# A change to a kernel

A Trainium2 kernel in raw Bass. Each change is traced through the code before it is run; then its result is given, and at the end why.

## The inputs

From the reference program:

~~~python
kernel_name = 'mk_perceiver_d1_seqx_r4_3e5853'
~~~

The reference program's inputs, by name, type and shape:

~~~text
x: float32 [16, 64, 256]
ctx_1024: float32 [16, 256, 256]
mask_BxS2_bk0: bool [16, 256]
L0_xattn_Wq: float32 [256, 256]
L0_xattn_Wkv: float32 [256, 512]
L0_xattn_Wproj: float32 [256, 256]
L0_xattn_bproj: float32 [256]
L0_attn_norm_w: float32 [256]
L0_attn_norm_b: float32 [256]
L0_attn_in_proj_w: float32 [1024, 256]
L0_attn_conv_w: float32 [512, 1, 4]
L0_attn_conv_b: float32 [512]
L0_attn_x_proj_w: float32 [33, 512]
L0_attn_dt_w: float32 [512, 1]
L0_attn_dt_b: float32 [512]
L0_attn_A_log: float32 [512, 16]
L0_attn_D_skip: float32 [512]
L0_attn_out_proj_w: float32 [256, 512]
L0_ffn_w_gate: float32 [1024, 256]
L0_ffn_w_up: float32 [1024, 256]
L0_ffn_w_down: float32 [256, 1024]
~~~

## The kernel

This version passes the check below. Parts that the changes do not touch are left out, as marked.

~~~python
from contextlib import ExitStack
import concourse.bass as bass
from concourse import mybir
ALU = mybir.AluOpType
ACT = mybir.ActivationFunctionType
AX = mybir.AxisListType.X
F32 = mybir.dt.float32
BF16 = mybir.dt.bfloat16
U8 = mybir.dt.uint8
P = 128
B, L, D = 16, 64, 256
LK = 256
H, HD = 16, 16
KD = D // P
NT = B * L // P
# ... lines 16 to 24 left out
EPS = 1e-5
# ... lines 26 to 45 left out
NT_ACT = 3
PE, ACTE, DVE, POOL, SP = "tensor", "scalar", "vector", "pool", "sync"
# ... lines 48 to 72 left out
def build(nc, x, ctx_t, mask, wq, wkv, wproj, bproj, vecs, cons, win, wall, wout, wg, wu, wd, out):
    with ExitStack() as ctx:
        def sb(name, shape, dt=F32):
            return ctx.enter_context(nc.sbuf_tensor(name, shape, dt))
        from_one = {e: [] for e in (PE, ACTE, DVE, POOL, SP)}
        def sem(name, by=None):
            s = ctx.enter_context(nc.semaphore(name))
            if by is not None:
                from_one[by].append(s)
            return s
# ... lines 83 to 86 left out
        eps = sb("eps", [P, 1])
        neg_half = sb("neg_half", [P, 1])
        resid = sb("resid", [P, NT, D])
# ... lines 90 to 114 left out
        dtb = sb("dtb", [P, TG])
        bounce = nc.dram_tensor("bounce", (NG, NROWS, TG), F32).ap()
        bt = sb("bt", [P, GT, NH, HN])
        wgq = sb("wgq", [P, KD, FI], BF16)
        wuq = sb("wuq", [P, KD, FI], BF16)
        wdq = sb("wdq", [P, NFI, D], BF16)
        wsum = sb("wsum", [P, 6])
        wmean = sb("wmean", [P, 3])
        wpart = sb("wpart", [P, 6])
        winv = sb("winv", [P, 3])
        both = sb("both", [P, 27648])
        def first_use(at, n):
            return both[:, at:at + n]
        q2 = first_use(0, 1024).rearrange("p (a k b r q) -> p a k b r q", a=2, k=KD, b=2, r=2)
        sm = first_use(3072, 4096).rearrange("p (a n) -> p a n", a=UNITS)
        kt_sb = first_use(7168, 2048).rearrange("p (a k n) -> p a k n", a=2, k=KD)
        v_sb = first_use(9216, 2048).rearrange("p (a b k d) -> p a b k d", a=2, b=2, k=2)
        ctx_sb = first_use(11264, 2048).rearrange("p (a k n) -> p a k n", a=2, k=KD)
        maskf = first_use(13312, 1024).rearrange("p (a n) -> p a n", a=2)
        pt_sb = [first_use(*x).rearrange("p (u a q) -> p u a q", u=4, a=4) for x in ((1024, 2048), (14336, 2048))]
        wraw = [first_use(16384 + 2048 * n, 2048) for n in range(3)]
        wkv_sb = first_use(22528, 1024).rearrange("p (k n) -> p k n", k=KD)
        wq_sb = first_use(23552, 512).rearrange("p (k n) -> p k n", k=KD)
        mask_sb = first_use(24064, 1024).bitcast(U8)
        xn1 = first_use(25088, 256)
        xn1t = first_use(25344, 256).rearrange("p (k t) -> p k t", k=KD)
        wproj_sb = first_use(25600, 512).rearrange("p (k n) -> p k n", k=KD)
        bproj_sb = first_use(26112, 256)
        da = [both[:, 4096 * k:4096 * (k + 1)] for k in range(2)]
        cb = both[:, 8192:16384].rearrange("p (h t n) -> p h t n", h=NH, t=GT)
        bd = both[:, 16384:18432].rearrange("p (h t n) -> p h t n", h=NH, t=GT)
        h_sb = both[:, 18432:22528].rearrange("p (k n) -> p k n", k=RING_H)
        g_sb = both[:, 22528:26624].rearrange("p (k n) -> p k n", k=RING_G)
        ut = both[:, 26624:27648].rearrange("p (i t d) -> p i t d", i=2, t=GT)
        f_h = [xnt[:, 0, D * k:D * (k + 1)] for k in range(2)]
        f_hi = [xnt[:, 1, D * k:D * (k + 1)] for k in range(2)]
        f_hqb = [dtb[:, P * k:P * (k + 1)].bitcast(BF16) for k in range(2)]
        f_hqtb = [dtb[:, P * (2 + k):P * (3 + k)].bitcast(BF16).rearrange("p (k t) -> p k t", k=KD)
                  for k in range(2)]
        f_s = [sb(f"f_s{t}", [P, 16]) for t in range(NT)]
        f_sg = [xc[:, 2 * k:2 * k + 2].rearrange("p a t -> p (a t)") for k in range(2)]
        f_gu = [zst[:, 0, 2 * k:2 * k + 2].rearrange("p a t -> p (a t)") for k in range(2)]
        f_gi = [delta[:, 2 * k:2 * k + 2].rearrange("p a t -> p (a t)") for k in range(2)]
        f_gqb = [both[:, 16384 + 512 * k:16896 + 512 * k].bitcast(BF16) for k in range(2)]
        f_gqtb = [both[:, 17408 + 512 * k:17920 + 512 * k].bitcast(BF16).rearrange("p (k t) -> p k t", k=NFI)
                  for k in range(2)]
        f_o = [y1, z]
# ... lines 162 to 167 stand in the diff
        def half_of(w, n):
            return w[:, HALF_W * n:HALF_W * (n + 1)]
        wscratch = delta[:, 0:4].rearrange("p c t -> p (c t)")
        ps = ctx.enter_context(nc.psum_tensor("ps", [P, 8 * 512], F32))
        def bank(k, n=1):
            return ps[:, 512 * k:512 * (k + n)]
        def pairs_of_scores(tile, u):
            return tile.last() or tile.t == NT - 2 and u >= 5
        def pt_bank(tile, u):
            return bank(2 + u % 2 if pairs_of_scores(tile, u) else 5 + 2 * (u % 2))
        def score_bank(tile, u):
            return bank(u % 2 if tile.last() else u % 4)
        def x1t_bank(tile):
            return 7 if tile.first() else 6
        def x3t_bank(tile):
            return SPARE_BANK if tile.last() else 0 if tile.t == NT - 2 else 6
        def proj_bank(tile):
            return bank(4)[:, 0:D]
        def inflow_bank(hu):
            return INFLOW_BANKS[hu % 3]
        def kv_bank(tile, odd):
            return bank(5 if tile.first() and odd else 6)
        o_ps = bank(4)
        o_view = o_ps.rearrange("p (g r q) -> p g r q", g=4, r=2)
        loaded_kv, loaded_first = sem("loaded_kv"), sem("loaded_first")
        loaded_mask, loaded_x = sem("loaded_mask"), sem("loaded_x")
        loaded = sem("loaded")
        loaded2 = sem("loaded2")
        wraw_loaded = sem("wraw_loaded")
        ctx_loaded = [sem("ctx_loaded0"), sem("ctx_loaded1")]
        passed = sem("passed")
        consts = sem("consts")
        ln_stats = [sem(f"ln_stats{n}", DVE) for n in range(3)]
        ln_mv = [sem(f"ln_mv{n}", DVE) for n in range(3)]
        ln_ve = [sem(f"ln_ve{n}", POOL) for n in range(3)]
        ln_rstd = [sem(f"ln_rstd{n}", POOL) for n in range(3)]
        ln_out = [sem(f"ln_out{n}", DVE) for n in range(3)]
        xb_ready = sem("xb_ready", POOL)
        x1t_ready, x1t_sb = sem("x1t_ready", PE), sem("x1t_sb", ACTE)
        q_ready, q2_ready = sem("q_ready", PE), sem("q2_ready", DVE)
        k_ready = [sem("k_ready0", PE), sem("k_ready1", PE)]
        k_sb = [sem("k_sb0", ACTE), sem("k_sb1", DVE)]
        v_ready = [sem("v_ready0", PE), sem("v_ready1", PE)]
        v_in_sb = [sem("v_in_sb0", ACTE), sem("v_in_sb1", DVE)]
        maskf_ready = sem("maskf_ready", DVE)
        s_ready = sem("s_ready", PE)
        masked = sem("masked", DVE)
        expd = sem("expd", ACTE)
        rden_ready = sem("rden_ready", DVE)
        normed = sem("normed", POOL)
        pt_ready = sem("pt_ready", PE)
        pt_in_sb = [sem("pt_in_sb0", ACTE), sem("pt_in_sb1", DVE)]
        pv_done = sem("pv_done", PE)
        o_even_ready, att_ready = sem("o_even_ready", DVE), sem("att_ready", DVE)
        proj_ready, y1_ready = sem("proj_ready", PE), sem("y1_ready", DVE)
        resid_ready = sem("resid_ready", POOL)
        x3t_ready, xnt_ready = sem("x3t_ready", PE), sem("xnt_ready", ACTE)
        w_abs, w_sum, w_mean = sem("w_abs", ACTE), sem("w_sum"), sem("w_mean")
        w_inv, w_step = sem("w_inv"), sem("w_step")
        w_scaled, w_clipped = sem("w_scaled"), sem("w_clipped")
        a_exp, a_ready = sem("a_exp"), sem("a_ready")
        inproj_ready, z_sb = sem("inproj_ready", PE), sem("z_sb", ACTE)
        conv_step, xc_ready = sem("conv_step", DVE), sem("xc_ready", ACTE)
        first_tap = sem("first_tap", ACTE)
        z_silu, z_late = sem("z_silu", ACTE), sem("z_late", DVE)
        last_norm = sem("last_norm", POOL)
        pr_ready, bsb_ready = sem("pr_ready", PE), sem("bsb_ready", ACTE)
        bounced, dt_loaded, delta_ready = sem("bounced"), sem("dt_loaded"), sem("delta_ready", ACTE)
        dt_spread = sem("dt_spread", PE)
        bt_ready, bt_sb, bd_ready = sem("bt_ready", PE), sem("bt_sb", DVE), sem("bd_ready", POOL)
        u_ready, xc_staged = sem("u_ready", DVE), sem("xc_staged", ACTE)
        ut_ready = sem("ut_ready", PE)
        ut_dve, ut_act = sem("ut_dve", DVE), sem("ut_act", ACTE)
        c_loaded = [sem(f"c_loaded{n}") for n in range(NH * GT)]
        da_zero, da_ready, da_first = sem("da_zero", POOL), sem("da_ready", ACTE), sem("da_first", ACTE)
        half_in = sem("half_in", PE)
        db_ready, h_ready = sem("db_ready", PE), sem("h_ready", DVE)
# ... lines 245 to 254 stand in the diff
        f_gate, f_up, f_silu = sem("f_gate", PE), sem("f_up", PE), sem("f_silu", ACTE)
        f_max2 = sem("f_max2", DVE)
        f_gu_ready, f_cl2, f_inv2 = sem("f_gu_ready", DVE), sem("f_cl2", DVE), sem("f_inv2", DVE)
        f_a, f_os, f_gi_ready = sem("f_a", DVE), sem("f_os", POOL), sem("f_gi_ready", ACTE)
        f_gq, f_gqt, f_gqt_sb = sem("f_gq", DVE), sem("f_gqt", PE), sem("f_gqt_sb", ACTE)
        f_down, f_out = sem("f_down", PE), sem("f_out", DVE)
        stored = [sem("stored0", SP), sem("stored1", SP)]
        N_FIRST, N_LOADED, N_LOADED2 = 16 * 2, 16 * 5, 16 * 3
        N_CONSTS, N_LATE_CONSTS = 4, 4 + 1 + NC
        def count(n):
            return (max(n, 0) if isinstance(n, int) else n) + 1
        def start(eng, name):
            for s in from_one[name]:
                eng.sem_inc(s, 1)
        def lagged(tile, u, lag, first, fn, only=None):
            v = u - lag
            if v >= UNITS or v < 0 and first:
                return
            if only is None or v % UNITS in only:
                fn(tile if v >= 0 else tile.step(-1), v % UNITS)
        def over_tiles(eng, body):
            for t in range(NT):
                body(Tile(t // 2, t % 2), t == 0, t == NT - 1)
        class Half:
            def __init__(self, hu):
                self.hu, self.g, self.idx = hu, hu // (NC * NH * GT), hu // (NH * GT)
                self.c, self.nh, self.tt = self.idx % NC, hu // GT % NH, hu % GT
                self.slot = hu // GT
                self.block = self.nh * GT + self.tt
        def ring_x(g, c):
            return (g * NC + c) % RING_X
        def ring_d(g, c):
            return (g * NC + c) % RING_D
        def bursts(rounds):
            return (max(rounds, 0) + 1) // 2
        def convolved(g, c):
            return NC * DC + (c + 1) * (DC - 1) if g else (c + 1) * DC
        def weights_scaled(t):
            return (f_sgs, count(t + 1)) if t < NT_ACT else (f_sgs_pool, count(t - NT_ACT + 1))
        def f_turn(k):
            return bank(k)[:, 0:P].bitcast(BF16)
        def f_down_ps(t):
            return bank(3 if t % 2 and t > 2 else 2)[:, 0:D]
        def inner_parts(t):
            if t < NT - 1:
                return [slice(0, FI)]
            return [slice(0, FI // 2), slice(FI // 2, FI)]
# ... lines 302 to 305 left out
        def _(sp):
# ... lines 307 to 317 left out
            sp.dma_start(resid[:, 1:], x[P:].rearrange("(t p) d -> p t d", p=P)).then_inc(loaded, 16)
# ... lines 319 to 817 left out
        def _(act):
            start(act, ACTE)
            act.dma_start(resid[:, 0], x[0:P]).then_inc(loaded_x, 16)
# ... lines 821 to 903 left out
            def silu_xc(g, c):
                act.wait_ge(conv_step, count(convolved(g, c)))
                act.activation(xc[:, ring_x(g, c)], xc[:, ring_x(g, c)], ACT.Silu).then_inc(xc_ready, 1)
# ... lines 907 to 916 left out
            def normal_input(t):
                s = f_s[t]
                act.wait_ge(f_nm, count(t + 1))
                if t == 0:
                    act.wait_ge(inproj_ready, count(NG * 2 * NC))
                act.activation(f_h[t % 2], resid[:, t], ACT.Identity, scale=s[:, C_RS:C_RS + 1],
                               bias=f_nmean[:, t:t + 1]).then_inc(f_xn_act, 1)
            def round_input(t):
                act.wait_ge(f_inv, count(t + 1))
                act.wait_ge(f_hq, count(t - 1))
                act.activation(f_hi[t % 2], f_h[t % 2], ACT.Copy, scale=f_s[t][:, C_INV:C_INV + 1], bias=MAGIC
                               ).then_inc(f_hi_act, 1)
            def silu_gates_of(g, tt, k):
                act.wait_ge(inproj_ready, count(g * 2 * NC + NC + tt + 1))
                act.activation(zst[:, g, tt], bank(k), ACT.Silu).then_inc(z_sb, 1)
            def silu_gates(g, tts=slice(0, GT)):
# ... lines 933 to 935 left out
                act.activation(gates, gates, ACT.Silu).then_inc(z_silu, 1)
# ... lines 937 to 1034 left out
            half_slot(7, 1)
            copy_gates(1, 1, SPARE_BANK)
            stage_xc(4, (z_sb, NC + 2 - 1))
            half_slot(8, 0)
            copy_ut(4, SPARE_BANK)
            half_slot(8, 1)
            copy_gates(1, 2, SPARE_BANK)
            half_slot(9, 0)
            copy_gates(1, 3, SPARE_BANK)
            stage_xc(5, (z_sb, 2 * NC - 1))
            half_slot(9, 1)
            silu_gates(1)
            copy_ut(5, SPARE_BANK)
            slot(10)
            copy_yz(0, 0, SPARE_BANK)
            copy_yz(0, 1, SPARE_BANK)
            stage_xc(6, (yz_sb, 2))
            slot(11)
            copy_ut(6, SPARE_BANK)
            slot(12)
            stage_xc(7, (x2_ready, 2))
            slot(13)
            copy_ut(7, SPARE_BANK)
            normal_input(0)
            copy_yz(0, 2, SPARE_BANK)
            slot(14)
            normal_input(1)
            copy_yz(0, 3, SPARE_BANK)
            round_input(0)
            slot(15)
            round_input(1)
            copy_input(0, SPARE_BANK)
            copy_input(1, SPARE_BANK)
            normal_input(2)
            def silu_gate(t):
                act.wait_ge(f_gate, count(t + 1))
                act.wait_ge(*weights_scaled(t))
                act.wait_ge(f_gu_ready, count(t - 1))
                act.activation(f_sg[t % 2], bank(6, 2), ACT.Silu, scale=f_s[t][:, C_SG:C_SG + 1]).then_inc(f_silu, 1)
            def round_inner(t):
                act.wait_ge(f_a, count(t + 1))
                act.wait_ge(f_gq, count(t - 1))
                for cols in inner_parts(t):
                    act.activation(f_gi[t % 2][:, cols], f_gu[t % 2][:, cols], ACT.Copy,
                                   scale=f_s2[t][:, C_A:C_A + 1], bias=MAGIC).then_inc(f_gi_ready, 1)
            def copy_inner(t):
                act.wait_ge(f_down, count(t - 1))
                for n, cols in enumerate(inner_parts(t)):
# ... lines 1083 to 1088 stand in the diff
            round_input(2)
            act.wait_ge(db_ready, count(NB))
            silu_gate(1)
            round_inner(0)
            copy_input(2, 4)
            copy_yz(1, 0, 2)
            silu_gate(2)
            copy_yz(1, 1, 2)
            round_inner(1)
            round_inner(2)
            copy_input(3, 4)
            copy_yz(1, 2, 2)
            copy_inner(0)
            silu_gate(3)
            copy_yz(1, 3, 2)
            copy_inner(1)
            round_inner(3)
            copy_input(4, 4)
            silu_gate(4)
            copy_inner(2)
            copy_input(5, 4)
            copy_inner(3)
            silu_gate(5)
            round_inner(4)
            copy_input(6, 4)
            silu_gate(6)
            round_inner(5)
            copy_input(7, 4)
            copy_inner(4)
            silu_gate(7)
            round_inner(6)
            copy_inner(5)
            copy_inner(6)
            round_inner(7)
            copy_inner(7)
        @block.vector
        def _(dve):
            start(dve, DVE)
            dve.memset(ones[:], 1.0).then_inc(consts, 1)
            dve.memset(eps[:], EPS).then_inc(consts, 1)
            dve.memset(neg_half[:], -0.5).then_inc(consts, 1)
            dve.memset(bank(4), 0.0).then_inc(consts, 1)
            def ln_first(n, tile, src, src_sem, src_val):
                if src_sem is not None:
                    dve.wait_ge(src_sem, count(src_val))
                dve.wait_ge(ln_mv[n], count(tile.t))
                dve.bn_stats(stats[n][:], src).then_inc(ln_stats[n], 1)
                dve.wait_ge(ln_rstd[n], count(tile.t))
                dve.wait_ge(ln_stats[n], count(tile.t + 1))
                dve.sem_inc(passed, 1)
                dve.bn_aggr(meanvar[n][:], stats[n][:]).then_inc(ln_mv[n], 1)
            def ln_second(n, tile, src, dst):
                dve.wait_ge(ln_rstd[n], count(tile.t + 1))
                dve.tensor_scalar(dst, src, meanvar[n][:, 0:1], rstd[n][:, 0:1], ALU.subtract, ALU.mult
                                  ).then_inc(ln_out[n], 1)
            def x_of(tile):
                return resid[:, bass.ds(tile.t, 1)].rearrange("p a d -> p (a d)")
# ... lines 1146 to 1152 left out
            def copy_queries(tile):
                dve.wait_ge(q_ready, count(tile.t + 1))
                dve.wait_ge(s_ready, count(tile.t * 8 - 8))
                for r in range(2):
                    dve.tensor_scalar(q2[:, tile.par, :, :, r], bank(6)[:, 0:D].rearrange("p (k b q) -> p k b q", k=KD, b=2),
                                      con[:, CON_PAR + r:CON_PAR + r + 1], -QSCALE, ALU.mult, ALU.mult
# ... lines 1159 to 1163 left out
            def make_mask(tile):
                dve.wait_ge(masked, count(tile.t * 16 - 16))
                dve.tensor_scalar(maskf[:, tile.par], mask_sb[:, bass.ds(tile.t * TK, TK)], HUGE, None, ALU.mult
                                  ).then_inc(maskf_ready, 1)
            def mask_scores(tile, u):
# ... lines 1169 to 1172 left out
                dve.sem_inc(passed, 1)
                for q in range(2):
                    dve.tensor_tensor_reduce(sm[:, u, q * LK:(q + 1) * LK], score_bank(tile, u)[:, q * LK:(q + 1) * LK],
                                             maskf[:, tile.par, q * LK:(q + 1) * LK], 1.0, HUGE, ALU.add,
# ... lines 1177 to 1185 left out
            def pick_heads(tile):
                dve.wait_ge(pv_done, count(tile.t * 2 + 2))
                dve.wait_ge(att_ready, count(tile.t))
                dve.tensor_scalar(o_even[:], o_view[:, :, 0], con[:, CON_PAR:CON_PAR + 1], None, ALU.mult
# ... lines 1190 to 1192 left out
                dve.scalar_tensor_tensor(att[:], o_view[:, :, 1], con[:, CON_PAR + 1:CON_PAR + 2], o_even[:],
                                         ALU.mult, ALU.add).then_inc(att_ready, 1)
            def add_proj(tile):
# ... lines 1196 to 1198 left out
                dve.tensor_tensor(y1[:], proj_bank(tile), x_of(tile), ALU.add).then_inc(y1_ready, 1)
# ... lines 1200 to 1207 left out
            def body(tile, first, last):
                nxt, prev = tile.step(1), tile.step(-1)
                for u in range(UNITS):
# ... lines 1211 to 1255 left out
                    if tile.t == W_MEAN and u == 5:
# ... lines 1257 to 1259 left out
                        dve.tensor_reduce(wmean[:], wpart[:].rearrange("p (n h) -> p n h", h=2), AX, ALU.add
                                          ).then_inc(w_mean, 1)
                        dve.wait_ge(w_mean, 2)
                        dve.tensor_scalar(wmean[:], wmean[:], 1.0 / (D * FI), EPS, ALU.mult, ALU.max
# ... lines 1264 to 1273 left out
            def late_constants():
                dve.tensor_copy(identb[:], ident).then_inc(consts, 1)
                for c in range(NC):
                    dve.tensor_scalar(diagd[:, c], ident, vec[:, VEC_D + c:VEC_D + c + 1], None, ALU.mult
                                      ).then_inc(consts, 1)
            def convolve(g, c):
# ... lines 1280 to 1285 left out
                for back in range(g, DC):
                    tap = DC - 1 - back
                    w = vec[:, VEC_CONVW + c * DC + tap:VEC_CONVW + c * DC + tap + 1]
                    if back == 0:
                        dve.tensor_scalar(acc, inner, w, vec[:, VEC_CONVB + c:VEC_CONVB + c + 1], ALU.mult,
                                          ALU.add).then_inc(conv_step, 1)
                    else:
                        if back > g:
                            dve.wait_ge(conv_step, count(convolved(g, c) - DC + back))
                        dve.scalar_tensor_tensor(acc[:, :, back:], inner[:, :, 0:L - back], w, acc[:, :, back:],
                                                 ALU.mult, ALU.add).then_inc(conv_step, 1)
# ... lines 1297 to 1312 left out
            def scan(hu):
# ... lines 1314 to 1321 left out
                else:
                    dve.wait_ge(da_ready, count(HN * (e.slot + 1)))
                dve.wait_ge(g_ready, count(hu - RING_H + 1))
                dve.tensor_tensor_scan(h_sb[:, hu % RING_H], da[e.slot % 2][:, e.tt * HU:(e.tt + 1) * HU],
                                       bank(inflow_bank(hu), 2), 0.0, ALU.mult, ALU.add).then_inc(h_ready, 1)
            def gate(i):
                g, c = i // NC, i % NC
                dve.wait_ge(y_acc, count(NH * GT * (i + 1)))
                dve.wait_ge(z_silu, count(g + 1))
                gates = zst[:, g, :, c * P:(c + 1) * P]
                dve.tensor_tensor(gates, bank(Y_BANK).rearrange("p (t d) -> p t d", t=GT), gates, ALU.mult
                                  ).then_inc(yz_ready, 1)
            def u_of(i):
                g, c = i // NC, i % NC
                dve.wait_ge(delta_ready, count(i + 1))
                dve.wait_ge(xc_ready, count(i + 1))
                dve.wait_ge(ut_ready, count(i - 1))
                if g:
                    dve.wait_ge(xc_staged, count(c + 1))
                x_of_block = bank(SPARE_BANK) if g else xc[:, ring_x(g, c)]
                dve.tensor_tensor(u_sb[:, i % 2], x_of_block, delta[:, ring_d(g, c)], ALU.mult
                                  ).then_inc(u_ready, 1)
            def copy_late_gate():
                dve.wait_ge(inproj_ready, count(NC + 3))
                dve.tensor_copy(zst[:, 0, 2], bank(Y_BANK)).then_inc(z_late, 1)
            def copy_b(g, k):
                dve.wait_ge(bt_ready, count(g + 1))
                if g:
                    dve.wait_ge(bd_ready, count(NH * GT))
                dve.tensor_copy(bt[:].rearrange("p t h n -> p (t h n)"), bank(k)[:, 0:GT * DS]).then_inc(bt_sb, 1)
            def copy_ut(i, k):
                dve.wait_ge(ut_ready, count(i + 1))
                dve.wait_ge(db_ready, count(bursts(NH * GT * (i - 1))))
                dve.tensor_copy(ut[:, i % 2].rearrange("p t d -> p (t d)"), bank(k)
                                ).then_inc(ut_dve, 1)
            def add_scan(g, half):
                dve.wait_ge(resid_ready, count(NT))
                for tt in (2 * half, 2 * half + 1):
                    r = resid[:, g * GT + tt]
                    dve.wait_ge(outproj_ready, count(g * GT + 2 * half + 2))
                    dve.tensor_tensor(r, bank(SPARE_BANK if g == 0 else 3)
                                      [:, tt % 2 * D:(tt % 2 + 1) * D], r, ALU.add).then_inc(x2_ready, 1)
            def input_row(t):
                return resid[:, t]
            def ffn_statistics(t):
                s = f_s[t]
                dve.wait_ge(x2_ready, count(t + 1))
                dve.bn_stats(s[:, C_ST:C_ST + 6], input_row(t)).then_inc(f_st, 1)
# ... lines 1370 to 1375 stand in the diff
                    return s[:, c:c + n]
                if t < NT_ACT:
                    dve.wait_ge(f_xn_act, count(t + 1))
                else:
                    dve.wait_ge(f_xn, count(t - NT_ACT + 1))
                dve.tensor_reduce(col(C_M), f_h[t % 2], AX, ALU.max, apply_absolute_value=True).then_inc(f_max, 1)
                dve.wait_ge(f_max, count(t + 1))
                dve.tensor_scalar(col(C_CL), col(C_M), EPS, 1.0 / 127.0, ALU.max, ALU.mult).then_inc(f_cl, 1)
                dve.wait_ge(f_cl, count(t + 1))
                dve.reciprocal(col(C_INV), col(C_CL)).then_inc(f_inv, 1)
                if t < NT_ACT:
                    dve.tensor_scalar(col(C_SG, 2), wmean[:, 0:2], col(C_CL), None, ALU.mult).then_inc(f_sgs, 1)
            def product(t):
                dve.wait_ge(f_silu, count(t + 1))
                dve.wait_ge(f_up, count(t + 1))
                dve.wait_ge(f_gi_ready, count(t - 1))
                dve.tensor_tensor(f_gu[t % 2], bank(0, 2), f_sg[t % 2], ALU.mult).then_inc(f_gu_ready, 1)
            def largest(t):
                dve.wait_ge(f_gu_ready, count(t + 1))
                dve.tensor_reduce(f_s2[t][:, C_M2:C_M2 + 1], f_gu[t % 2], AX, ALU.max,
                                  apply_absolute_value=True).then_inc(f_max2, 1)
            def inner_scale(t):
                s2, up_scale = f_s2[t], f_s[t][:, C_SU:C_SU + 1]
                def col(c):
                    return s2[:, c:c + 1]
                dve.wait_ge(f_max2, count(t + 1))
                dve.wait_ge(*weights_scaled(t))
                dve.tensor_scalar(col(C_CL2), col(C_M2), up_scale, EPS, ALU.mult, ALU.max).then_inc(f_cl2, 1)
                dve.wait_ge(f_cl2, count(t + 1))
                dve.reciprocal(col(C_INV2), col(C_CL2)).then_inc(f_inv2, 1)
                dve.wait_ge(f_inv2, count(t + 1))
                dve.tensor_scalar(col(C_A), col(C_INV2), up_scale, 127.0, ALU.mult, ALU.mult).then_inc(f_a, 1)
            def inner_to_bf16(t):
                dve.wait_ge(f_gqt, count(t - 1))
                for n, cols in enumerate(inner_parts(t)):
                    dve.wait_ge(f_gi_ready, count(t + 1 + n))
                    dve.tensor_scalar(f_gqb[t % 2][:, cols], f_gi[t % 2][:, cols], MAGIC, 127.0, ALU.subtract, ALU.min
                                      ).then_inc(f_gq, 1)
            def output(t):
                dve.wait_ge(f_down, count(t + 1))
                dve.wait_ge(f_os, count(t + 1))
                dve.wait_ge(stored[t % 2], count(t // 2 * 16))
                dve.scalar_tensor_tensor(f_o[t % 2][:], f_down_ps(t), f_s2[t][:, C_OUT:C_OUT + 1], input_row(t),
                                         ALU.mult, ALU.add).then_inc(f_out, 1)
            pick_heads(t7)
            u_of(0)
            dve.wait_ge(pv_done, count(NT * 2))
            dve.wait_ge(v_ready[1], count(NT))
            dve.wait_ge(q_ready, count(NT))
            copy_b(0, 3)
            copy_ut(0, 6)
            add_proj(t7)
            u_of(1)
            norm_y1(t7)
            copy_ut(1, 1)
            u_of(2)
            for hu in range(NHU):
                scan(hu)
                if hu == 0:
                    copy_late_gate()
                    u_of(3)
                if hu % (NH * GT) == 2 and hu > NH * GT:
                    gate(hu // (NH * GT) - 1)
                if hu in (5, 9, 11, 13):
                    convolve(1, (5, 9, 11, 13).index(hu))
                if hu in (28, 35, 41, 49):
                    u_of(NC + (28, 35, 41, 49).index(hu))
                if hu == 22:
                    copy_b(1, SPARE_BANK)
                if hu == 47:
                    add_scan(0, 0)
                if hu == 59:
                    add_scan(0, 1)
                if hu in (50, 52, 60, 61):
                    ffn_statistics((50, 52, 60, 61).index(hu))
                if hu in (54, 56):
                    input_scale((54, 56).index(hu))
            dve.wait_ge(yzt_ready, count(GT))
            dve.wait_ge(db_ready, count(NB))
            input_scale(2)
# ... lines 1456 to 1461 stand in the diff
            inner_scale(1)
            inner_to_bf16(0)
            input_scale(3)
            product(2)
            largest(2)
            inner_scale(2)
            inner_to_bf16(1)
# ... lines 1469 to 1490 stand in the diff
            largest(5)
            inner_scale(5)
            inner_to_bf16(4)
            product(6)
            largest(6)
            inner_scale(6)
            inner_to_bf16(5)
            output(3)
            product(7)
            inner_to_bf16(6)
            largest(7)
            inner_scale(7)
            output(4)
            output(5)
            inner_to_bf16(7)
            output(6)
            output(7)
        @block.gpsimd
        def _(pool):
            start(pool, POOL)
            def rstds(n, tile):
                pool.wait_ge(ln_mv[n], count(tile.t + 1))
                pool.tensor_tensor(vareps[n][:], meanvar[n][:, 1:2], eps[:], ALU.add).then_inc(ln_ve[n], 1)
                pool.wait_ge(ln_ve[n], count(tile.t + 1))
                pool.wait_ge(ln_out[n], count(tile.t))
                pool.tensor_tensor(rstd[n][:], vareps[n][:], neg_half[:], ALU.pow).then_inc(ln_rstd[n], 1)
            def x_of(tile):
                return resid[:, bass.ds(tile.t, 1)].rearrange("p a d -> p (a d)")
            def add_bias(tile):
                pool.wait_ge(ln_out[0], count(tile.t + 1))
                pool.tensor_tensor(x_of(tile), x_of(tile), bproj_sb[:], ALU.add).then_inc(xb_ready, 1)
            def normalise(tile, u):
                pool.wait_ge(rden_ready, count(tile.t * 8 + (u + 1)))
                pool.sem_inc(passed, 1)
                for q in range(2):
                    s = sm[:, u, q * LK:(q + 1) * LK]
                    pool.tensor_scalar(s, s, rden[:, u, q:q + 1], 1.0, ALU.mult, ALU.mult).then_inc(normed, 1)
            def body(tile, first, last):
                nxt, prev = tile.step(1), tile.step(-1)
                for u in range(UNITS):
                    if u == POOL_RSTD0 and not last:
                        rstds(0, nxt)
                    if u == 2 and first:
                        pool.wait_ge(loaded, N_LOADED)
                        add_bias(tile)
                    if u == POOL_BIAS and not last:
                        add_bias(nxt)
                    if u == POOL_RSTD1 and not first:
                        rstds(1, prev)
                    if u == POOL_RSTD2 + last and not first:
                        rstds(2, prev)
                        pool_resid(prev)
                    normalise(tile, u)
            def pool_resid(tile):
                pool.wait_ge(ln_out[1], count(tile.t + 1))
                pool.tensor_tensor(x_of(tile), y1[:], z[:], ALU.add).then_inc(resid_ready, 1)
            pool.wait_ge(consts, N_CONSTS)
            pool.wait_ge(loaded_x, 16)
            t0 = Tile(0, 0)
            rstds(0, t0)
            over_tiles(pool, body)
            t7 = Tile(0, NT - 1)
            def norm_last_z():
                pool.wait_ge(ln_rstd[2], count(NT))
                pool.wait_ge(x3t_ready, count(NT - 1))
                pool.tensor_scalar(xn3[:], z[:], meanvar[2][:, 0:1], rstd[2][:, 0:1], ALU.subtract, ALU.mult
                                   ).then_inc(last_norm, 1)
            def spread_b(g, nh, tt):
                pool.wait_ge(bt_sb, count(g + 1))
                if g:
                    pool.wait_ge(db_ready, count(bursts((NC - 1) * NH * GT + nh * GT + tt + 1)))
                pool.tensor_tensor(
                    bd[:, nh, tt].rearrange("p (n t) -> p n t", n=HN),
                    con[:, CON_BAND:CON_BAND + QR].unsqueeze(1).broadcast_to([P, HN, QR]),
                    bt[:, tt, nh].unsqueeze(2).broadcast_to([P, HN, QR]),
                    ALU.mult).then_inc(bd_ready, 1)
            def weigh(hu):
                e = Half(hu)
                pool.wait_ge(h_ready, count(hu + 1))
                pool.wait_ge(c_loaded[e.block], 16 * (e.g + 1))
                pool.wait_ge(y_acc, count(hu - RING_G + 1))
                pool.tensor_tensor(g_sb[:, hu % RING_G].rearrange("p (n s t) -> p s n t", n=HN, s=2),
                                   h_sb[:, hu % RING_H].rearrange("p (s n t) -> p s n t", n=HN, s=2),
                                   cb[:, e.nh, e.tt].rearrange("p (n s t) -> p s n t", n=HN, s=2), ALU.mult
                                   ).then_inc(g_ready, 1)
# ... lines 1576 to 1599 stand in the diff
            def scale_weights_of(t):
                s = f_s[t]
                pool.wait_ge(f_cl, count(t + 1))
                pool.tensor_scalar(s[:, C_SG:C_SG + 2], wmean[:, 0:2], s[:, C_CL:C_CL + 1], 1.0, ALU.mult, ALU.mult
                                   ).then_inc(f_sgs_pool, 1)
            def scale_output(t):
                s2 = f_s2[t]
                pool.wait_ge(f_cl2, count(t + 1))
                pool.tensor_scalar(s2[:, C_OUT:C_OUT + 1], s2[:, C_CL2:C_CL2 + 1], wmean[:, 2:3], 1.0 / 127.0, ALU.mult,
                                   ALU.mult).then_inc(f_os, 1)
            def rounded_to_bf16(t):
                if t == 0:
                    pool.wait_ge(delta_ready, count(NG * NC))
                pool.wait_ge(f_hi_act, count(t + 1))
                input_to_bf16(t)
            def round_input(t):
                pool.wait_ge(f_inv, count(t + 1))
                pool.wait_ge(f_hq, count(t - 1))
                pool.tensor_scalar(f_hi[t % 2], f_h[t % 2], f_s[t][:, C_INV:C_INV + 1], MAGIC, ALU.mult, ALU.add
                                   ).then_inc(f_hi_ready, 1)
                pool.wait_ge(f_hi_ready, count(t - NT_ACT + 1))
                input_to_bf16(t)
            pool.wait_ge(s_ready, count(NT * 8))
            pool.wait_ge(pt_ready, count(NT * 8))
            pool.wait_ge(w_step, 6)
            for k in range(2):
                pool.memset(da[k].rearrange("p (s t) -> p s t", t=L)[:, :, 0:1], 0.0).then_inc(da_zero, 1)
            for b in range(NH * GT):
                if b == 2:
                    rstds(1, t7)
                if b == GT:
                    rstds(2, t7)
                    norm_last_z()
                spread_b(0, b // GT, b % GT)
            pool.wait_ge(proj_ready, count(NT))
            for hu in range(NHU - 1):
                weigh(hu)
                if hu == 2:
                    pool_resid(t7)
                if 23 <= hu < 23 + NH * GT:
                    spread_b(1, (hu - 23) // GT, (hu - 23) % GT)
                if hu in (48, 50, 60):
                    offset_input((48, 50, 60).index(hu))
                if hu in (54, 56):
# ... lines 1644 to 1664 stand in the diff
            round_input(7)
            scale_weights_of(7)
            scale_output(5)
            scale_output(6)
            scale_output(7)
def kernel(**inputs):
    import numpy as np
    import concourse.bacc as bacc
    from concourse.bass_utils import run_bass_kernel_spmd
    a = {k: np.asarray(v) for k, v in inputs.items()}
    def per_partition(v):
        v = v.reshape(v.shape[0] // P, P, *v.shape[1:])
        return np.moveaxis(v, 0, 1)
    def rows(v):
        return per_partition(v).reshape(P, -1)
    x_proj = a["L0_attn_x_proj_w"]
    wall = np.zeros((DI, P), np.float32)
    wall[:, :DS] = x_proj[1 + DS:].T
    wall[:, DS] = x_proj[0]
    wall[:, B_ROW:B_ROW + DS] = x_proj[1:1 + DS].T
    head = np.arange(P)
    cons = np.concatenate([
        np.eye(P),
        head[:, None] // HD % 2 == np.arange(2)[None],
        head[:, None] % QR == np.arange(QR)[None],
    ], axis=1).astype(np.float32)
    arrays = {
        "x": a["x"].reshape(B * L, D),
        "ctx_t": a["ctx_1024"].reshape(NT, TK, KD, P).transpose(0, 3, 2, 1),
        "mask": np.broadcast_to(a["mask_BxS2_bk0"].reshape(1, B * LK), (P, B * LK)),
        "wq": a["L0_xattn_Wq"],
        "wkv": a["L0_xattn_Wkv"],
        "wproj": a["L0_xattn_Wproj"],
        "bproj": np.broadcast_to(a["L0_xattn_bproj"][None], (P, D)),
        "vecs": np.concatenate([
            rows(a["L0_attn_conv_w"].reshape(DI, DC)), rows(a["L0_attn_conv_b"]), rows(a["L0_attn_dt_w"]),
            rows(a["L0_attn_dt_b"]), rows(a["L0_attn_D_skip"]), rows(a["L0_attn_A_log"]),
            rows(a["L0_attn_norm_w"]), rows(a["L0_attn_norm_b"])], axis=1),
        "cons": cons,
        "win": per_partition(a["L0_attn_in_proj_w"].T),
        "wall": per_partition(wall),
        "wout": per_partition(a["L0_attn_out_proj_w"].T),
        "wg": rows(a["L0_ffn_w_gate"].T),
        "wu": rows(a["L0_ffn_w_up"].T),
        "wd": rows(a["L0_ffn_w_down"].T),
    }
    arrays = {k: np.ascontiguousarray(v) for k, v in arrays.items()}
    nc = bacc.Bacc("TRN2", target_bir_lowering=False, num_devices=1)
# ... lines 1713 to 1718 left out
~~~

## The check

Each version is built for the chip and then run in the instruction-level simulator with its race detector on. The run must end, and the outputs must be finite and agree with the reference within bounds. A version can fail by a data race, a semaphore race, a deadlock, NaN or inf, wrong values, a read of memory that it has not written, or a refusal by the build. The simulator fills memory that was never written with NaN and refuses most reads of bytes that still belong to an earlier tile.

## Change 1, to the kernel above

~~~diff
--- before.py
+++ after.py
@@ -162,6 +162,7 @@
         (C_ST, C_MV, C_VE, C_RS, C_M, C_CL, C_INV, C_SG, C_SU) = (0, 6, 8, 9, 10, 11, 12, 13, 14)
         f_s2 = [sb(f"f_s2{t}", [P, 5]) for t in range(NT)]
         f_nmean = sb("f_nmean", [P, NT_ACT])
+        f_warm = sb("f_warm", [P, 1])
         C_M2, C_CL2, C_INV2, C_A, C_OUT = range(5)
         wq3 = [w[:].rearrange("p k n -> p (k n)") for w in (wgq, wuq, wdq)]
         HALF_W = KD * FI // 2
@@ -245,10 +246,10 @@
         g_ready, y_seed, y_acc = sem("g_ready", POOL), sem("y_seed", PE), sem("y_acc", PE)
         yz_ready, yzt_ready, yz_sb = sem("yz_ready", DVE), sem("yzt_ready", PE), sem("yz_sb", ACTE)
         outproj_ready, x2_ready = sem("outproj_ready", PE), sem("x2_ready", DVE)
-        f_st, f_ve, f_rs = sem("f_st", DVE), sem("f_ve", POOL), sem("f_rs", POOL)
+        f_st, f_rs = sem("f_st", DVE), sem("f_rs", POOL)
         f_sgs_pool = sem("f_sgs_pool", POOL)
         f_nm, f_xn_act, f_hi_act = sem("f_nm", POOL), sem("f_xn_act", ACTE), sem("f_hi_act", ACTE)
-        f_xn, f_max, f_cl = sem("f_xn", POOL), sem("f_max", DVE), sem("f_cl", DVE)
+        f_xn, f_max, f_cl = sem("f_xn", DVE), sem("f_max", DVE), sem("f_cl", DVE)
         f_inv, f_sgs = sem("f_inv", DVE), sem("f_sgs", DVE)
         f_hi_ready, f_hq = sem("f_hi_ready", POOL), sem("f_hq", POOL)
         f_hqt, f_hqt_sb = sem("f_hqt", PE), sem("f_hqt_sb", ACTE)
@@ -1083,6 +1084,7 @@
                     act.wait_ge(f_gqt, count(t + 1 + n))
                     act.activation(f_gqtb[t % 2].rearrange("p k t -> p (k t)")[:, cols], f_inner(n)[:, cols], ACT.Copy
                                    ).then_inc(f_gqt_sb, 1)
+            act.activation(f_warm[:], eps[:], ACT.Silu).then_inc(passed, 1)
             act.wait_ge(y_seed, count(NG * NC))
             act.wait_ge(u_ready, count(NG * NC))
             silu_gate(0)
@@ -1370,6 +1372,15 @@
                 dve.wait_ge(f_st, count(t * 2 + 1))
                 dve.sem_inc(passed, 1)
                 dve.bn_aggr(s[:, C_MV:C_MV + 2], s[:, C_ST:C_ST + 6]).then_inc(f_st, 1)
+            def normal_input(t):
+                s = f_s[t]
+                dve.wait_ge(f_rs, count(t + 1))
+                if t - 2 < NT_ACT:
+                    dve.wait_ge(f_hi_act, count(t - 1))
+                else:
+                    dve.wait_ge(f_hi_ready, count(t - 1 - NT_ACT))
+                dve.tensor_scalar(f_h[t % 2], input_row(t), s[:, C_MV:C_MV + 1], s[:, C_RS:C_RS + 1], ALU.subtract,
+                                  ALU.mult).then_inc(f_xn, 1)
             def input_scale(t):
                 s = f_s[t]
                 def col(c, n=1):
@@ -1456,6 +1467,7 @@
             product(0)
             largest(0)
             inner_scale(0)
+            normal_input(3)
             product(1)
             gate(NG * NC - 1)
             largest(1)
@@ -1469,22 +1481,26 @@
             add_scan(1, 0)
             ffn_statistics(4)
             ffn_statistics(5)
+            normal_input(4)
+            input_scale(4)
             inner_to_bf16(2)
-            input_scale(4)
             product(3)
             largest(3)
             inner_scale(3)
+            normal_input(5)
             input_scale(5)
             add_scan(1, 1)
             ffn_statistics(6)
             inner_to_bf16(3)
+            ffn_statistics(7)
             output(0)
-            ffn_statistics(7)
+            normal_input(6)
             input_scale(6)
             product(4)
             largest(4)
             inner_scale(4)
             output(1)
+            normal_input(7)
             input_scale(7)
             product(5)
             output(2)
@@ -1576,24 +1592,14 @@
             def input_rstd(t):
                 s = f_s[t]
                 pool.wait_ge(f_st, count(t * 2 + 2))
-                pool.tensor_tensor(s[:, C_VE:C_VE + 1], s[:, C_MV + 1:C_MV + 2], eps[:], ALU.add).then_inc(f_ve, 1)
-                pool.wait_ge(f_ve, count(t + 1))
-                pool.tensor_tensor(s[:, C_RS:C_RS + 1], s[:, C_VE:C_VE + 1], neg_half[:], ALU.pow).then_inc(f_rs, 1)
-                pool.wait_ge(f_rs, count(t + 1))
+                pool.tensor_scalar(s[:, C_RS:C_RS + 1], s[:, C_MV + 1:C_MV + 2], EPS, -0.5, ALU.add, ALU.pow
+                                   ).then_inc(f_rs, 1)
             def offset_input(t):
                 s = f_s[t]
                 input_rstd(t)
+                pool.wait_ge(f_rs, count(t + 1))
                 pool.tensor_scalar(f_nmean[:, t:t + 1], s[:, C_MV:C_MV + 1], s[:, C_RS:C_RS + 1], -1.0, ALU.mult,
                                    ALU.mult).then_inc(f_nm, 1)
-            def normal_input(t):
-                s = f_s[t]
-                input_rstd(t)
-                if t - 2 < NT_ACT:
-                    pool.wait_ge(f_hi_act, count(t - 1))
-                else:
-                    pool.wait_ge(f_hi_ready, count(t - 1 - NT_ACT))
-                pool.tensor_scalar(f_h[t % 2], resid[:, t], s[:, C_MV:C_MV + 1], s[:, C_RS:C_RS + 1], ALU.subtract,
-                                   ALU.mult).then_inc(f_xn, 1)
             def input_to_bf16(t):
                 pool.wait_ge(f_hqt, count(t - 1))
                 pool.tensor_scalar(f_hqb[t % 2], f_hi[t % 2], MAGIC, 127.0, ALU.subtract, ALU.min).then_inc(f_hq, 1)
@@ -1644,21 +1650,21 @@
                     rounded_to_bf16((54, 56).index(hu))
             weigh(NHU - 1)
             rounded_to_bf16(2)
-            normal_input(3)
+            input_rstd(3)
             round_input(3)
             scale_weights_of(3)
             scale_output(0)
             scale_output(1)
-            normal_input(4)
-            normal_input(5)
+            input_rstd(4)
+            input_rstd(5)
             round_input(4)
             scale_weights_of(4)
             scale_output(2)
             round_input(5)
             scale_weights_of(5)
             scale_output(3)
-            normal_input(6)
-            normal_input(7)
+            input_rstd(6)
+            input_rstd(7)
             round_input(6)
             scale_weights_of(6)
             scale_output(4)
~~~

### Trace

1. Hunks in order:
 - Adds SBUF `f_warm` [P,1].
 - Drops semaphore `f_ve`; moves the start increment of `f_xn` from POOL to DVE.
 - ACT gains a `Silu` of `eps` into `f_warm`, incrementing `passed`.
 - DVE gains `normal_input(t)`: reads `resid[:, t]`, `C_MV`, `C_RS`; writes `f_h[t % 2]`; waits on `f_rs` and `f_hi_act` or `f_hi_ready`.
 - DVE calls it for 3, 4, 5, 6, 7. `input_scale(4)` moves ahead of `inner_to_bf16(2)`, and `ffn_statistics(7)` ahead of `output(0)`.
 - Pool: `input_rstd` becomes one `tensor_scalar` with add and pow, the trailing `f_rs` wait goes into `offset_input`, and Pool `normal_input` is replaced by `input_rstd` for 3 to 7.

2. `f_warm`. Who writes `eps` before this read? DVE does: `dve.memset(eps[:], EPS).then_inc(consts, 1)`. Pool runs `pool.wait_ge(consts, N_CONSTS)` with four increments, and ACT's earlier `normal_input(0)` waits on `f_nm`, which Pool raises much later. The read is therefore ordered through Pool. Nobody reads `f_warm`, and it has one writer. Four bytes per partition is small growth. `passed` is already incremented from both DVE and Pool by `sem_inc`, and no printed line waits on it. The left-out lines cannot be checked for one. Silu is used by the neighbouring `silu_gate`, and operands [P,1] in SBUF are legal for ScalarE.

3. Start value of `f_xn`. `start(dve, DVE)` adds 1. `input_scale(t)` waits for `count(t - NT_ACT + 1)`: t=3 needs 2, t=5 needs 4, t=7 needs 6. After `normal_input(3)` the value is 2, after 5 it is 4, after 7 it is 6. Each call precedes its `input_scale` on DVE. The wait also supplies the same-engine read-after-write that the Trainium skill's Vector page says the DRAIN does not give: the reduce reads `f_h` only once the increment has landed.

4. `input_rstd`. Is a wait missing inside it? It waits on `f_st` for `count(t * 2 + 2)`. For t=3 that is 9, and DVE gives 1 + 2*4 = 9 after `ffn_statistics(3)` at hu 61. The only intermediate, `C_VE`, is no longer used. For t=0 to 2, `offset_input` reads `C_RS` on Pool, and its first act after `input_rstd` is `pool.wait_ge(f_rs, count(t + 1))`, so that read stays covered. For t from 3 the only reader of `C_RS` is DVE `normal_input`, which waits for `f_rs` at `count(t + 1)`: 5 for t=3, and Pool has made 1 + 4 by then; 9 for t=7, and 1 + 8. The value is (var + 1e-5)^-0.5, as before. Pool already runs `ALU.pow` in `tensor_tensor` and an immediate in `tensor_scalar`; the Trainium skill does not say anything against the pair, and all operands are SBUF fp32.

5. Can back-to-back `input_rstd(4)` and `input_rstd(5)` let one increment stand for the other? Each Q7 core is strictly FIFO by the skill's TensorE page, and an instruction completes when all eight cores are done, so 5 cannot complete before 4. `f_rs` has Pool as its only incrementer.

6. Overwriting `f_h[t % 2]`. Its previous contents belong to t-2.
 - t=3: the readers are ACT `round_input(1)` and DVE's reduce in `input_scale(1)`. The wait is `f_hi_act` at count(2)=3, meaning start plus `round_input(0)` and `(1)`. The reduce was waited through `f_max`.
 - t=4: `f_hi_act` at count(3)=4, `round_input(2)`.
 - t=5: t-2=3 is not below 3, so `f_hi_ready` at count(1)=2, Pool `round_input(3)`.
 - t=7: count(3)=4, Pool `round_input(5)`.
 All readers are covered. The writer of t-2 is covered too: `f_xn_act` for 1 and 2, or DVE's own `f_xn`. The matmul readers of `xnt` were finished before ACT's `normal_input(0)` by `inproj_ready`, which DVE inherits.

7. Inputs of `normal_input`. `resid[:, t]` is written by `add_scan` on DVE, and `ffn_statistics(t)` waits for `x2_ready` at count(t+1) before it. `C_MV` is written by `bn_aggr` with `f_st`; `f_rs` is raised only after Pool saw that. Pool `round_input(t)` now reads `f_h` written by DVE: `pool.wait_ge(f_inv, count(t + 1))` follows DVE's `f_xn` wait, so it is ordered.

8. Waits removed from Pool: `f_hi_act` and `f_hi_ready` inside `normal_input`. Does `round_input(3)`, writing `f_hi[1]`, still stand behind ACT's write for t=1? `rounded_to_bf16(1)` waited on `f_hi_act` at 3, and `f_hq` at count(2)=3 covers its read. It does.

9. Deadlock, t=3. DVE stops after `inner_scale(0)` for `f_rs` 5. Pool needs `weigh(63)`, then `f_hi_act` 4 from ACT `round_input(2)`, then `f_hqt` 2. `round_input(2)` needs `silu_gate(0)`, already implied by `product(0)`, and `f_inv` 4 from `input_scale(2)`, already issued. `weigh(63)` needs all scans, issued before, and a `y_acc` count from PE. Could PE hold that behind `product(1)`? The PE code is left out. Work needing `product(1)` includes the up product of t=2, and that needs the rounded input 2, which itself comes after `weigh(63)`; the needed `y_acc` likely comes earlier in the old order as well. No cycle is visible.

10. t=4. DVE has issued `input_scale(3)`, `inner_scale(1)`, `add_scan(1, 0)` and statistics 4 and 5. Pool before `input_rstd(4)`: `round_input(3)` needs `f_inv` 5 (issued), `input_to_bf16(3)` needs `f_hqt` 3 (transpose of t=1, already used by `product(1)`), and `scale_output(0)` and `(1)` need `f_cl2` 2 and 3 (issued). It flows without `inner_to_bf16(2)`, now later. t=5: `input_rstd(5)` follows at once, with `f_st` 13 already met.

11. t=6. Pool must pass `round_input(4)` (`f_inv` 6, from `input_scale(4)`), `scale_output(2)`, `round_input(5)` (`f_inv` 7, from `input_scale(5)`), `input_to_bf16(5)` (`f_hqt` 5, transpose of t=3, implied by `product(3)`), and `scale_output(3)` (`inner_scale(3)`). All are issued before `normal_input(6)`. `f_st` is 15 after statistics 6. t=7: needs `f_st` 17; statistics 7 now stand before `output(0)`, and `x2_ready` 9 comes from `add_scan(1, 1)`. `round_input(5)` is already done. Each prerequisite is ahead of the waiter.

12. Weighing. No printed line leaves an access unordered or a wait unmeetable. The riskiest new access is DVE's write of `f_h[t % 2]` against the rounding on ACT or Pool, closed by `dve.wait_ge(f_hi_act, count(t - 1))` and its `f_hi_ready` twin. The remaining doubt lies in the unseen PE order and any unseen user of `passed`. The forecast is a pass.

Verdict before the run: it passes the check (chance of passing: 90 in 100).

### Result

The version was refused by the build.

~~~text
AssertionError: tensor_scalar on nc.gpsimd: op0=add and op1=pow must each be one of bypass, add, subtract, mult, max, min, is_equal, is_gt, is_ge, is_le, is_lt, the Pool engine's TENSOR_SCALAR op set (neuron-cc: NCC_IXCG966 "Instruction engine check failed (Pool)"; a bit-vector op pair is a Vector-engine-only form there, NCC_IBIR766). not_equal and the bit-vector ops run on nc.vector.tensor_scalar; divide, pow, mod and abs_max on neither engine's tensor_scalar
  line 1524, in build: @block.gpsimd
  line 1648, in _: offset_input((48, 50, 60).index(hu))
  line 1599, in offset_input: input_rstd(t)
  line 1595, in input_rstd: pool.tensor_scalar(s[:, C_RS:C_RS + 1], s[:, C_MV + 1:C_MV + 2], EPS, -0.5, ALU.add, ALU.pow
~~~

## Trying a fix

The message refuses `pool.tensor_scalar` with op0=add and op1=pow: pow is outside the Pool engine's op set for that instruction, and the message says neither engine's `tensor_scalar` has it. Change 1 set this off by folding the two `tensor_tensor` lines of `input_rstd` into one. The build stops at its first call, through `offset_input` at hu 48, so t=0; the calls for t=3 to 7 share the body. Step 4 met the pair and let it pass, though the accepted kernel ran pow on Pool only in `tensor_tensor`. The repair must supply the add and the pow as separate `tensor_tensor` instructions, with `f_ve` between them because the pow reads `C_VE`. Moving the pow to DVE's `tensor_scalar` would be refused too. No other printed `tensor_scalar` uses pow.

~~~diff
--- before.py
+++ after.py
@@ -247,5 +247,5 @@
         yz_ready, yzt_ready, yz_sb = sem("yz_ready", DVE), sem("yzt_ready", PE), sem("yz_sb", ACTE)
         outproj_ready, x2_ready = sem("outproj_ready", PE), sem("x2_ready", DVE)
-        f_st, f_rs = sem("f_st", DVE), sem("f_rs", POOL)
+        f_st, f_ve, f_rs = sem("f_st", DVE), sem("f_ve", POOL), sem("f_rs", POOL)
         f_sgs_pool = sem("f_sgs_pool", POOL)
         f_nm, f_xn_act, f_hi_act = sem("f_nm", POOL), sem("f_xn_act", ACTE), sem("f_hi_act", ACTE)
@@ -1593,6 +1593,7 @@
                 s = f_s[t]
                 pool.wait_ge(f_st, count(t * 2 + 2))
-                pool.tensor_scalar(s[:, C_RS:C_RS + 1], s[:, C_MV + 1:C_MV + 2], EPS, -0.5, ALU.add, ALU.pow
-                                   ).then_inc(f_rs, 1)
+                pool.tensor_tensor(s[:, C_VE:C_VE + 1], s[:, C_MV + 1:C_MV + 2], eps[:], ALU.add).then_inc(f_ve, 1)
+                pool.wait_ge(f_ve, count(t + 1))
+                pool.tensor_tensor(s[:, C_RS:C_RS + 1], s[:, C_VE:C_VE + 1], neg_half[:], ALU.pow).then_inc(f_rs, 1)
             def offset_input(t):
                 s = f_s[t]
~~~

Both instructions are forms the accepted kernel already built. `f_ve` starts at 1 and gains one per t, so `count(t + 1)` is met by the add just issued. `offset_input` and DVE's `normal_input` keep their `f_rs` waits. The semaphore returns to its former count, and only `f_warm` adds space. The remaining risk is a race or deadlock in the moved `normal_input` calls that the refusal hid; the left-out PE order is likely harmless. Chance of passing: 88 in 100.

The patched version passed the check.

The patched version passed: the build accepts `input_rstd`, and the check finds no race or deadlock in it; it was not run on a chip. The patch cures the fault and gives up only the fusion of the add and the pow. The try's "must" was too strong for the add: the message lists add in the Pool `tensor_scalar` set, so only the pow had to leave that instruction. The moved `normal_input` calls and the `f_warm` activation stay, passed together and not tested apart. The forecast's "likely harmless" about the PE order was a guess, since it rests on left-out lines. No other printed place needs mending.

## Why change 1 failed

The rule that decides the case is the build's op set for one instruction on one engine. It comes from the compiler's engine check, which the assertion cites, and it applies while the Pool block is traced, before any semaphore or ordering question. What protected these lines before the change was the choice of instruction: the power was taken by `pool.tensor_tensor` with the constant tile `neg_half`, a form that the same build accepts.

On a chip. The build refuses this version, so no program exists and nothing reaches a chip.

The trace in hindsight. Step 4 went wrong. It reached the deciding line and closed it with "Pool already runs `ALU.pow` in `tensor_tensor` and an immediate in `tensor_scalar`". That joins two legal facts about different instructions, and neither shows that the pair is legal in one.

The printed code gave a warning. Both printed rstd computations on Pool were written as two `tensor_tensor` ops, with constant tiles `eps` and `neg_half` memset for them, though Pool passes immediates to `tensor_scalar` elsewhere. The printed Pool `tensor_scalar` calls of the kernel use mult, add, subtract or min. This suggested an op limit per instruction.

Step 12 repeated the miss by naming the `f_h[t % 2]` write as the riskiest access and leaving the new op pair out. The counts in steps 3, 6 and 9 to 11 agree with the printed lines on recount, and the patched version keeps that DVE normalisation.

To carry over. When a change writes a `tensor_scalar` for Pool, by fusing two ops or in any other way, check each of its ops against the Pool `TENSOR_SCALAR` set that the message lists; pow accepted in `tensor_tensor` does not make it legal there.
